# A change to a kernel

A Trainium2 kernel in raw Bass. Each change is traced through the code before it is run; then its result is given, and at the end why.

## The inputs

From the reference program:

~~~python
kernel_name = 'mk_adaln_ffn_d1_seqx_r8_412954'
_drawn_inputs = setup_inputs
def setup_inputs(seed: int=0):
    np.random.seed(seed)
    _w = jnp.asarray
    def _rec_inputs():
        import jax
        import jax.numpy as jnp
        _rk = jax.random.key(seed)
        x = -7.109e-05 + 0.9999 * jax.random.normal(jax.random.fold_in(_rk, 1), (64, 32, 256), jnp.float32)
        _lenS = 32 - jax.random.randint(jax.random.fold_in(_rk, 7), (64,), 0, max(1, 32 // 4) + 1, jnp.int32)
        _lenS2 = 32 - jax.random.randint(jax.random.fold_in(_rk, 8), (64,), 0, max(1, 32 // 4) + 1, jnp.int32)
        itok_B_1_198 = jax.random.randint(jax.random.fold_in(_rk, 11), (64,), 1, 199, jnp.int32)
        return (x, itok_B_1_198)
    x, itok_B_1_198 = _rec_inputs()
    def _L0_cond_setup():
        import jax, jax.numpy as jnp
        import numpy as np
        B, C, T = (128, 32, 256)
        S, D = (200, 32)
        key = jax.random.key(seed)
        k1, k2, k3 = jax.random.split(key, 3)
        x = jax.random.normal(k1, (B, C, T), dtype=jnp.float32)
        conditions = jax.random.randint(k2, (B,), 0, S, dtype=jnp.int64)
        weights = jax.random.normal(k3, (S, C, D), dtype=jnp.float32) / jnp.sqrt(jnp.float32(C))
        return {'x': x, 'conditions': conditions, 'weights': weights}
    _L0_cond_all = _L0_cond_setup()
    _L0_cond_in = {k: v for k, v in _L0_cond_all.items() if k in ('weights',)}
    del _L0_cond_all
    def _L0_ffn_setup():
        import jax, jax.numpy as jnp
        import numpy as np
        H = 256
        I = 176
        E = 8
        K = 2
        B, S = (2, 256)
        key = jax.random.key(seed)
        k0, k1, k2, k3, k4 = jax.random.split(key, 5)
        scale = 1.0 / np.sqrt(H)
        x = jax.random.normal(k0, (B, S, H), dtype=jnp.float32)
        Wr = jax.random.normal(k1, (H, E), dtype=jnp.float32) * scale
        Wg = jax.random.normal(k2, (E, H, I), dtype=jnp.float32) * scale
        Wu = jax.random.normal(k3, (E, H, I), dtype=jnp.float32) * scale
        Wd = jax.random.normal(k4, (E, I, H), dtype=jnp.float32) * (1.0 / np.sqrt(I))
        return {'x': x, 'Wr': Wr, 'Wg': Wg, 'Wu': Wu, 'Wd': Wd}
    _L0_ffn_all = _L0_ffn_setup()
    _L0_ffn_in = {k: v for k, v in _L0_ffn_all.items() if k in ('Wr', 'Wg', 'Wu', 'Wd')}
    del _L0_ffn_all
    return {'x': x, 'itok_B_1_198': itok_B_1_198, 'L0_cond_weights': _L0_cond_in['weights'], 'L0_ffn_Wr': _L0_ffn_in['Wr'], 'L0_ffn_Wg': _L0_ffn_in['Wg'], 'L0_ffn_Wu': _L0_ffn_in['Wu'], 'L0_ffn_Wd': _L0_ffn_in['Wd']}
def setup_inputs(seed=0):
    import zlib
    import numpy as np
    out = dict(_drawn_inputs(seed))
    spreads = {}
    factors = {}
    for name, (base, spread) in spreads.items():
        noise = np.random.default_rng([zlib.crc32(name.encode()), seed]).standard_normal(out[name].shape)
        drawn = base * np.exp(spread * noise) if base else spread * noise
        out[name] = jnp.asarray(drawn.astype(out[name].dtype))
    for name, factor in factors.items():
        out[name] = (out[name] * factor).astype(out[name].dtype)
    return out
~~~

## The kernel

This version passes the check below. Lines that stand in the diff are not repeated here, as marked.

~~~python
from contextlib import ExitStack
import concourse.bass as bass
from concourse import mybir
ALU = mybir.AluOpType
ACT = mybir.ActivationFunctionType
AX_X = mybir.AxisListType.X
F32 = mybir.dt.float32
F32R = mybir.dt.float32r
I32 = mybir.dt.int32
P = 128
DMA = 16
def adaln_ffn_kernel(nc, x, token_id, cond_w, w_router, w_gate, w_up, w_down, out):
    B, C, H = x.shape
    S, _, D = cond_w.shape
    E, _, I = w_gate.shape
    TOK = B * D
    F = E * I
    FT = F // P
    KT = H // P
    NT = 512
    CH = TOK // NT
    G = TOK // P
    GC = NT // P
    Q = P // C
    assert C == D == 32 and F % P == 0 and H % P == 0 and TOK % NT == 0 and E == 8
    WP = 4
    EP = E // WP
    PF = EP * I
    STAGE = 3
    DT = 3
    DP = -(-FT // DT)
# ... lines 32 to 40 stand in the diff
    comb_rows = comb_dram.rearrange("(e g) p -> e (g p)", e=E)
    expert_rows = []
    for j in range(FT):
        rows = []
        for e in range(j * P // I, (j * P + P - 1) // I + 1):
            rows.append((e, max(e * I - j * P, 0), min((e + 1) * I - j * P, P)))
        expert_rows.append(rows)
    def piece_of(j):
        return (j * P + P - 1) // PF
# ... lines 50 to 66 stand in the diff
        wr_stage = sb("wr_stage", [P, KT, E])
        wr_parts = sb("wr_parts", [P, KT, 2 * E], F32R)
        gu_stage = sb("gu_stage", [P, STAGE, 2, KT, PF])
        d_stage = sb("d_stage", [P, DSTAGE, DT, H])
        wg_hi = sb("wg_hi", [P, KT, F], F32R)
        wg_lo = sb("wg_lo", [P, KT, F], F32R)
        wu_hi = sb("wu_hi", [P, KT, F], F32R)
        wu_lo = sb("wu_lo", [P, KT, F], F32R)
        wd_hi = sb("wd_hi", [P, FT, H], F32R)
        wd_lo = sb("wd_lo", [P, FT, H], F32R)
        ident = sb("ident", [P, P])
        rank = sb("rank", [P, E])
        logit = sb("logit", [P, G, 2 * E])
        prob = sb("prob", [P, G, E])
        pick = sb("pick", [P, G, E])
        first = sb("first", [P, G, E])
        left = sb("left", [P, G, E])
        best = sb("best", [P, 6, G])
# ... lines 85 to 114 stand in the diff
        wr_hi_done = sem("wr_hi_done")
        wr_done = sem("wr_done")
        gu_hi_done = sem("gu_hi_done")
        gu_lo_done = sem("gu_lo_done")
# ... lines 119 to 124 stand in the diff
        comb_t_ready = sem("comb_t_ready")
        comb_t_done = sem("comb_t_done")
        gate_ready = sem("gate_ready")
        up_ready = sem("up_ready")
        silu_done = sem("silu_done")
        su_done = sem("su_done")
        hid_done = sem("hid_done")
# ... lines 132 to 137 stand in the diff
        def dist(slot_of, j):
            d = 1
            while slot_of((j - d) % FT) != slot_of(j):
                d += 1
            return d
        def bank_of(j):
            return 2 if j == FT - 1 else j % 2
        def wait_tile(eng, semaphore, c, j):
            if isinstance(c, int):
# ... lines 147 to 157 stand in the diff
                             ).then_inc(x_in[c], DMA)
            def load_gate_up(w):
                if w >= STAGE:
                    sp.wait_ge(gu_hi_done, w - STAGE + 1)
                    sp.wait_ge(gu_lo_done, w - STAGE + 1)
                for n, src in enumerate((w_gate, w_up)):
                    for k in range(KT):
                        dst = gu_stage[:, w % STAGE, n, k, :].rearrange("p (e i) -> p e i", e=EP)
                        sp.dma_start(dst, src[w * EP:(w + 1) * EP, k * P:(k + 1) * P, :]
                                     .rearrange("e p i -> p e i")).then_inc(gu_in[w], DMA)
            def load_down(w):
                if w >= DSTAGE:
                    sp.wait_ge(d_hi_done, w - DSTAGE + 1)
                    sp.wait_ge(d_lo_done, w - DSTAGE + 1)
                n = min(DT, FT - w * DT)
                sp.dma_start(d_stage[:, w % DSTAGE, 0:n, :], wd_v[:, w * DT:w * DT + n, :]
                             ).then_inc(d_in[w], DMA)
            load_gate_up(0)
            load_down(0)
            load_gate_up(1)
            load_gate_up(2)
            load_down(1)
            def broadcast_comb(c, j):
                for e, lo, hi in expert_rows[j]:
                    sp.dma_start(comb_bc[lo:hi, j, :],
                                 comb_rows[e:e + 1, bass.ts(c, NT)].broadcast_to((hi - lo, NT))
                                 ).then_inc(comb_in[j], DMA)
            sp.wait_ge(comb_t_done, 1)
            sp.dma_start(comb_dram, comb_t[:, :]).then_inc(comb_out, DMA)
            sp.wait_ge(comb_out, DMA)
            for j in range(FT):
                broadcast_comb(0, j)
            load_gate_up(3)
            load_down(2)
            load_down(3)
            with sp.Fori(1, CH) as c:
                for j in range(FT):
                    wait_tile(sp, hid_done, c - 1, j)
# ... lines 196 to 215 stand in the diff
                    s = slice(w * PF, (w + 1) * PF)
                    last = pool.tensor_tensor(lo[:, :, s], gu_stage[:, w % STAGE, n, :, :],
                                              hi[:, :, s].bitcast(F32), ALU.subtract)
                last.then_inc(gu_lo_done, 1)
            def low_parts_down(w):
                n = min(DT, FT - w * DT)
                pool.wait_ge(d_hi_done, w + 1)
                s = slice(w * DT, w * DT + n)
                pool.tensor_tensor(wd_lo[:, s, :], d_stage[:, w % DSTAGE, 0:n, :],
                                   wd_hi[:, s, :].bitcast(F32), ALU.subtract).then_inc(d_lo_done, 1)
            for w in range(WP):
                low_parts_gate_up(w)
# ... lines 228 to 240 stand in the diff
                    last = act.activation(hi[:, :, w * PF:(w + 1) * PF], gu_stage[:, w % STAGE, n, :, :],
                                          ACT.Copy)
                last.then_inc(gu_hi_done, 1)
            def high_parts_down(w):
                n = min(DT, FT - w * DT)
# ... lines 246 to 289 stand in the diff
                    activate(c, j)
                    if j == LAG:
# ... lines 292 to 319 stand in the diff
            def low_parts_z(n):
# ... lines 321 to 341 stand in the diff
                instruction.then_inc(route, 1)
                dve.wait_ge(route, step[0])
# ... lines 344 to 355 stand in the diff
            def take_best(of, value, mask):
                routed(dve.reduce_max(best[:, value, :], of, AX_X))
                routed(dve.tensor_tensor(pick[:, :, :], of, per_token(value), ALU.is_equal))
                routed(dve.tensor_tensor(pick[:, :, :], pick[:, :, :], rank_v, ALU.mult))
# ... lines 360 to 407 stand in the diff
                    g = c * GC + i
                    last = pe.matmul(z_bank[n % 4][:, i * P:(i + 1) * P], x_sb[:, g, k * P:(k + 1) * P],
                                     cond_diag[:, g, :, :].rearrange("p q d -> p (q d)"),
                                     start=True, stop=True)
                last.then_inc(z_ready, 1)
            pe.wait_ge(wr_done, 1)
            for g in range(G):
                if g % GC == 0:
# ... lines 416 to 422 stand in the diff
                parts = [(w, z, k) for k in range(KT) for w, z in ((w_hi, z_hi), (w_lo, z_hi), (w_hi, z_lo))]
                for m, (w, z, k) in enumerate(parts):
                    last = pe.matmul(bank_ap, w(k), z_at(z, k), start=(m == 0), stop=(m == len(parts) - 1))
                last.then_inc(done, 1)
            def gate_up(c, j):
# ... lines 428 to 439 stand in the diff
                if j == 0 and not (isinstance(c, int) and c == 0):
                    pe.wait_ge(out_t_done, KT * c)
                for k in range(KT):
                    hs = slice(k * P, (k + 1) * P)
# ... lines 444 to 478 stand in the diff
                    gate_up(c, j)
                    if j < LAG:
                        down(c - 1, FT - LAG + j)
                    else:
                        down(c, j - LAG)
                    if j == 3:
                        transpose_out(c - 1)
            for j in range(FT - LAG, FT):
                down(CH - 1, j)
            transpose_out(CH - 1)
def kernel(x, itok_B_1_198, L0_cond_weights, L0_ffn_Wr, L0_ffn_Wg, L0_ffn_Wu, L0_ffn_Wd):
    import numpy as np
    import concourse.bacc as bacc
    from concourse.bass_utils import run_bass_kernel_spmd
    nc = bacc.Bacc("TRN2", target_bir_lowering=False, num_devices=1)
    inputs = dict(x=x, token_id=itok_B_1_198, cond_w=L0_cond_weights, w_router=L0_ffn_Wr,
                  w_gate=L0_ffn_Wg, w_up=L0_ffn_Wu, w_down=L0_ffn_Wd)
    arrays, args = {}, []
    for name, value in inputs.items():
        a = np.ascontiguousarray(value)
        arrays[name] = a
        args.append(nc.dram_tensor(name, a.shape, mybir.dt.from_np(a.dtype), kind="ExternalInput").ap())
    args.append(nc.dram_tensor("out", arrays["x"].shape, F32, kind="ExternalOutput").ap())
    adaln_ffn_kernel(nc, *args)
    result = run_bass_kernel_spmd(nc, [arrays], core_ids=[0])
    return result.results[0]["out"]
~~~

## The check

Each version is built for the chip and then run in the instruction-level simulator with its race detector on. The run must end, and the outputs must be finite and agree with the reference within bounds. A version can fail by a data race, a semaphore race, a deadlock, NaN or inf, wrong values, a read of memory that it has not written, or a refusal by the build. The simulator fills memory that was never written with NaN and refuses most reads of bytes that still belong to an earlier tile.

## Change 1, to the kernel above

~~~diff
--- before.py
+++ after.py
@@ -32,9 +32,10 @@
     DSTAGE = 2
     HS = 4
     LAG = 2
+    LAG0 = 4
     x_v = x.rearrange("(g q) c t -> (q c) g t", q=Q)
     out_v = out.rearrange("(g q) c t -> (q c) g t", q=Q)
-    cond_rows = cond_w.rearrange("s c d -> (s c) d")
+    cond_rows = cond_w.rearrange("s c d -> s (c d)")
     wr_v = w_router.rearrange("(k p) e -> p k e", p=P)
     wd_v = w_down.rearrange("e i h -> (e i) h").rearrange("(j p) h -> p j h", p=P)
     comb_dram = nc.dram_tensor("comb_dram", [E * G, P], F32, kind="Internal").ap()
@@ -50,17 +51,13 @@
     with ExitStack() as ctx:
         def sb(name, shape, dt=F32):
             return ctx.enter_context(nc.sbuf_tensor(name, shape, dt))
-        def bank(name):
-            return ctx.enter_context(nc.psum_tensor(name, [P, NT], F32))
+        def two_banks(name):
+            return ctx.enter_context(nc.psum_tensor(name, [P, 2, NT], F32))
         def sem(name):
             return ctx.enter_context(nc.semaphore(name))
         x_sb = sb("x_sb", [P, G, H])
-        ids = sb("ids", [P, B], I32)
-        ids_f = sb("ids_f", [P, B])
-        chan = sb("chan", [P, 1], I32)
-        chan_f = sb("chan_f", [P, 1])
-        row_idx = sb("row_idx", [P, G], I32)
-        cond_sb = sb("cond_sb", [P, G, D])
+        ids = sb("ids", [B, 1], I32)
+        row_idx = sb("row_idx", [B, 1], I32)
         cond_diag = sb("cond_diag", [P, G, Q, D])
         z_hi = sb("z_hi", [P, KT, TOK], F32R)
         z_lo = sb("z_lo", [P, KT, TOK], F32R)
@@ -85,30 +82,41 @@
         comb = sb("comb", [P, E, G])
         comb_t = sb("comb_t", [P, P])
         comb_bc = sb("comb_bc", [P, FT, NT])
+        cond_sb = comb_bc[0:B, 0:2, :].rearrange("b s n -> b (s n)")
+        cond_dc = comb_bc[0:B, 2:4, :].rearrange("b s (d c) -> b (s d) c", c=C)
         silu_g = sb("silu_g", [P, 2, NT])
-        hid = sb("hid", [P, 2, NT])
+        hid = sb("hid", [P, HS, NT])
         hid_hi = sb("hid_hi", [P, HS, NT], F32R)
         hid_lo = sb("hid_lo", [P, HS, NT], F32R)
         out_t = sb("out_t", [P, KT, NT])
-        ps_g = [bank("ps_g0"), bank("ps_g1")]
-        ps_u = [bank("ps_u0"), bank("ps_u1")]
-        ps_o = [bank("ps_o0"), bank("ps_o1")]
-        ps_s = [bank("ps_s0"), bank("ps_s1")]
-        gate_bank = [ps_s[0] if j == FT - 1 else ps_g[j % 2] for j in range(FT)]
-        up_bank = [ps_s[1] if j == FT - 1 else ps_u[j % 2] for j in range(FT)]
-        z_bank = [ps_g[0], ps_g[1], ps_u[0], ps_u[1]]
+        ps_g = two_banks("ps_g")
+        ps_u = two_banks("ps_u")
+        ps_o = two_banks("ps_o")
+        ps_s = two_banks("ps_s")
+        gate_bank = [ps_s[:, 0, :] if j == FT - 1 else ps_g[:, j % 2, :] for j in range(FT)]
+        up_bank = [ps_s[:, 1, :] if j == FT - 1 else ps_u[:, j % 2, :] for j in range(FT)]
+        z_bank = [ps_g[:, 0, :], ps_g[:, 1, :], ps_u[:, 0, :], ps_u[:, 1, :]]
+        logit_bank = ps_s[:, 0, 0:G * 2 * E]
+        comb_bank = ps_s[:, 1, 0:P]
+        tr_view = ps_s[:, :, :].rearrange("p k (g t) -> p k g t", g=GC)
+        M = D // Q
+        cond_t = ps_o[:, 0, :].rearrange("p (m b) -> p m b", m=M)
         ids_in = sem("ids_in")
         x_in = [sem(f"x_in{c}") for c in range(CH)]
         wr_in = sem("wr_in")
         gu_in = [sem(f"gu_in{w}") for w in range(WP)]
         d_in = [sem(f"d_in{w}") for w in range(DP)]
-        cond_in = [sem(f"cond_in{c}") for c in range(CH)]
+        cond_in = sem("cond_in")
         comb_out = sem("comb_out")
         comb_in = [sem(f"comb_in{j}") for j in range(FT)]
         stored = sem("stored")
         consts = sem("consts")
-        idx_step = sem("idx_step")
-        diag_done = sem("diag_done")
+        idx_done = sem("idx_done")
+        dc_act = sem("dc_act")
+        dc_dve = sem("dc_dve")
+        cond_t_ready = sem("cond_t_ready")
+        diag_act = sem("diag_act")
+        diag_dve = sem("diag_dve")
         z_ready = sem("z_ready")
         z_hi_done = sem("z_hi_done")
         z_lo_done = sem("z_lo_done")
@@ -119,6 +127,7 @@
         d_hi_done = sem("d_hi_done")
         d_lo_done = sem("d_lo_done")
         logit_ready = sem("logit_ready")
+        logit_done = sem("logit_done")
         route = sem("route")
         exp_done = sem("exp_done")
         comb_ready = sem("comb_ready")
@@ -132,6 +141,7 @@
         hi_done = sem("hi_done")
         lo_done = sem("lo_done")
         down_done = sem("down_done")
+        sum_ready = sem("sum_ready")
         out_t_done = sem("out_t_done")
         tr_ready = sem("tr_ready")
         add_done = sem("add_done")
@@ -147,11 +157,22 @@
                 if c * FT + j + 1 <= 0:
                     return
             eng.wait_ge(semaphore, c * FT + (j + 1))
+        ACT_R = 1
+        def columns_first(copy, half, *how):
+            ds = slice(half * D // 2, (half + 1) * D // 2)
+            src = cond_sb[:, :].rearrange("b (c d) -> b d c", c=C)[:, ds, :]
+            return copy(cond_dc[:, ds, :], src, *how)
+        def diagonal_blocks(copy, rs, *how):
+            for q in range(Q):
+                for r in rs:
+                    src = cond_t[r * C:(r + 1) * C, :, :].rearrange("c m (g q) -> c q g m", q=Q)
+                    dst = cond_diag[q * C:(q + 1) * C, :, q, :].rearrange("c g (m r) -> c r g m", r=Q)
+                    last = copy(dst[:, r, :, :], src[:, q, :, :], *how)
+            return last
         block = ctx.enter_context(nc.Block())
         @block.sync
         def _(sp):
-            sp.dma_start(ids[:, :], token_id.rearrange("(a b) -> a b", a=1).broadcast_to((P, B))
-                         ).then_inc(ids_in, DMA)
+            sp.dma_start(ids[:, :], token_id.rearrange("(b a) -> b a", a=1)).then_inc(ids_in, DMA)
             sp.dma_start(wr_stage[:, :, :], wr_v).then_inc(wr_in, DMA)
             for c in range(CH):
                 sp.dma_start(x_sb[:, c * GC:(c + 1) * GC, :], x_v[:, c * GC:(c + 1) * GC, :]
@@ -196,20 +217,18 @@
                     broadcast_comb(c, j)
         @block.gpsimd
         def _(pool):
-            pool.iota(chan[:, :], pattern=[[0, 1]], base=0, channel_multiplier=1).then_inc(consts, 1)
+            pool.memset(ident[:, :], 0.0).then_inc(consts, 1)
+            pool.wait_ge(consts, 1)
+            pool.affine_select(out=ident[:, :], in_=ident[:, :], compare_op=ALU.not_equal, fill=1.0,
+                               base=0, pattern=[[-1, P]], channel_multiplier=1).then_inc(consts, 1)
+            pool.wait_ge(idx_done, 1)
+            pool.indirect_dma_start(
+                out=cond_sb[:, :], out_offset=None, in_=cond_rows,
+                in_offset=bass.IndirectOffsetOnAxis(ap=row_idx[:, 0:1], axis=0),
+            ).then_inc(cond_in, DMA)
             pool.memset(cond_diag[:, :, :, :], 0.0).then_inc(consts, 1)
-            pool.memset(ident[:, :], 0.0).then_inc(consts, 1)
             for e in range(E):
                 pool.memset(rank[:, e:e + 1], float(E - e)).then_inc(consts, 1)
-            pool.wait_ge(idx_step, 5)
-            for g in range(G):
-                pool.indirect_dma_start(
-                    out=cond_sb[:, g, :], out_offset=None, in_=cond_rows,
-                    in_offset=bass.IndirectOffsetOnAxis(ap=row_idx[:, g:g + 1], axis=0),
-                ).then_inc(cond_in[g // GC], DMA)
-            pool.wait_ge(consts, 3)
-            pool.affine_select(out=ident[:, :], in_=ident[:, :], compare_op=ALU.not_equal, fill=1.0,
-                               base=0, pattern=[[-1, P]], channel_multiplier=1).then_inc(consts, 1)
             def low_parts_gate_up(w):
                 pool.wait_ge(gu_hi_done, w + 1)
                 for n, (hi, lo) in enumerate(((wg_hi, wg_lo), (wu_hi, wu_lo))):
@@ -228,13 +247,6 @@
                 low_parts_down(w)
         @block.scalar
         def _(act):
-            act.wait_ge(wr_in, DMA)
-            act.activation(wr_parts[:, :, 0:E], wr_stage[:, :, :], ACT.Copy).then_inc(wr_hi_done, 1)
-            for n in range(CH * KT):
-                c, k = divmod(n, KT)
-                act.wait_ge(z_ready, n + 1)
-                act.activation(z_hi[:, k, c * NT:(c + 1) * NT], z_bank[n % 4][:, :], ACT.Copy
-                               ).then_inc(z_hi_done, 1)
             def high_parts_gate_up(w):
                 act.wait_ge(gu_in[w], 2 * KT * DMA)
                 for n, hi in enumerate((wg_hi, wu_hi)):
@@ -246,44 +258,61 @@
                 act.wait_ge(d_in[w], DMA)
                 act.activation(wd_hi[:, w * DT:w * DT + n, :], d_stage[:, w % DSTAGE, 0:n, :],
                                ACT.Copy).then_inc(d_hi_done, 1)
-            high_parts_gate_up(0)
+            act.wait_ge(wr_in, DMA)
+            act.activation(wr_parts[:, :, 0:E], wr_stage[:, :, :], ACT.Copy).then_inc(wr_hi_done, 1)
+            act.wait_ge(cond_in, DMA)
+            columns_first(act.activation, 0, ACT.Copy).then_inc(dc_act, 1)
+            act.wait_ge(consts, 3)
+            act.wait_ge(cond_t_ready, 1)
+            diagonal_blocks(act.activation, range(ACT_R), ACT.Copy).then_inc(diag_act, 1)
+            for n in range(CH * KT):
+                c, k = divmod(n, KT)
+                act.wait_ge(z_ready, n + 1)
+                act.activation(z_hi[:, k, c * NT:(c + 1) * NT], z_bank[n % 4], ACT.Copy
+                               ).then_inc(z_hi_done, 1)
+                if n == 3:
+                    high_parts_gate_up(0)
             act.wait_ge(logit_ready, 1)
-            act.activation(logit[:, :, :], ps_s[0][:, 0:G * 2 * E].rearrange("p (g e) -> p g e", g=G),
-                           ACT.Copy).then_inc(exp_done, 1)
-            high_parts_down(0)
+            act.activation(logit[:, :, :], logit_bank.rearrange("p (g e) -> p g e", g=G), ACT.Copy
+                           ).then_inc(logit_done, 1)
+            high_parts_gate_up(1)
             act.wait_ge(route, 3)
             act.activation(prob[:, :, :], left[:, :, :], ACT.Exp).then_inc(exp_done, 1)
-            high_parts_gate_up(1)
-            act.wait_ge(comb_t_ready, 1)
-            act.activation(comb_t[:, :], ps_s[1][:, 0:P], ACT.Copy).then_inc(comb_t_done, 1)
+            high_parts_down(0)
             def activate(c, j):
                 wait_tile(act, gate_ready, c, j)
                 wait_tile(act, su_done, c, j - dist(lambda i: i % 2, j))
-                act.activation(silu_g[:, j % 2, :], gate_bank[j][:, :], ACT.Silu).then_inc(silu_done, 1)
+                act.activation(silu_g[:, j % 2, :], gate_bank[j], ACT.Silu).then_inc(silu_done, 1)
             def split_high(c, j):
                 wait_tile(act, hid_done, c, j)
                 wait_tile(act, down_done, c, j - dist(lambda i: i % HS, j))
-                act.activation(hid_hi[:, j % HS, :], hid[:, j % 2, :], ACT.Copy).then_inc(hi_done, 1)
+                act.activation(hid_hi[:, j % HS, :], hid[:, j % HS, :], ACT.Copy).then_inc(hi_done, 1)
             def evacuate(c):
-                wait_tile(act, down_done, c, FT - 1)
-                act.wait_ge(tr_ready, 2 * c) if not isinstance(c, int) or c > 0 else None
+                if not isinstance(c, int) or c > 0:
+                    act.wait_ge(tr_ready, KT * c)
                 for k in range(KT):
-                    act.activation(out_t[:, k, :], ps_o[k][:, :], ACT.Copy).then_inc(out_t_done, 1)
-            def store(c):
-                act.wait_ge(add_done, 2 * c + 2)
-                act.dma_start(out_v[:, bass.ts(c, GC), :], x_sb[:, bass.ts(c, GC), :]).then_inc(stored, DMA)
+                    if k < KT - 1:
+                        act.wait_ge(sum_ready, (KT - 1) * c + (k + 1))
+                    else:
+                        wait_tile(act, down_done, c, FT - 1)
+                    act.activation(out_t[:, k, :], ps_o[:, k, :], ACT.Copy).then_inc(out_t_done, 1)
+            for j in range(LAG0):
+                activate(0, j)
+                if j == 1:
+                    high_parts_gate_up(2)
+                if j == 2:
+                    high_parts_down(1)
+            act.wait_ge(comb_t_ready, 1)
+            act.activation(comb_t[:, :], comb_bank, ACT.Copy).then_inc(comb_t_done, 1)
             for j in range(FT):
-                activate(0, j)
                 split_high(0, j)
-                if j == 0:
-                    high_parts_gate_up(2)
+                if j + LAG0 < FT:
+                    activate(0, j + LAG0)
                 if j == 1:
-                    high_parts_down(1)
-                if j == 3:
                     high_parts_gate_up(3)
+                if j == 2:
+                    high_parts_down(2)
                 if j == 4:
-                    high_parts_down(2)
-                if j == 6:
                     high_parts_down(3)
             with act.Fori(1, CH) as c:
                 for j in range(FT):
@@ -292,28 +321,20 @@
                         evacuate(c - 1)
                     split_high(c, j)
                     if j == 6:
-                        store(c - 1)
+                        act.wait_ge(add_done, KT * c)
+                        act.dma_start(out_v[:, bass.ds((c - 1) * GC, GC), :],
+                                      x_sb[:, bass.ds((c - 1) * GC, GC), :]).then_inc(stored, DMA)
             evacuate(CH - 1)
-            store(CH - 1)
-            act.wait_ge(stored, CH * DMA)
+            for k in range(KT):
+                act.wait_ge(add_done, KT * (CH - 1) + k + 1)
+                at = slice((CH - 1) * GC, CH * GC), slice(k * P, (k + 1) * P)
+                act.dma_start(out_v[:, at[0], at[1]], x_sb[:, at[0], at[1]]).then_inc(stored, DMA)
+            act.wait_ge(stored, (CH - 1 + KT) * DMA)
         @block.vector
         def _(dve):
             dve.wait_ge(ids_in, DMA)
-            dve.tensor_scalar(ids_f[:, :], ids[:, :], 0.0, float(S - 1), ALU.max, ALU.min).then_inc(idx_step, 1)
-            dve.wait_ge(consts, 1)
-            dve.tensor_copy(chan_f[:, :], chan[:, :]).then_inc(idx_step, 1)
-            dve.wait_ge(idx_step, 2)
-            for q in range(1, Q):
-                s = slice(q * C, (q + 1) * C)
-                last = dve.tensor_scalar(chan_f[s, :], chan_f[s, :], float(-q * C), None, ALU.add)
-            last.then_inc(idx_step, 1)
-            dve.wait_ge(idx_step, 3)
-            ids_v = ids_f[:, :].rearrange("p (g q) -> p q g", q=Q)
-            for q in range(Q):
-                s = slice(q * C, (q + 1) * C)
-                last = dve.tensor_scalar(row_idx[s, :], ids_v[s, q, :], float(C), chan_f[s, 0:1],
-                                         ALU.mult, ALU.add)
-            last.then_inc(idx_step, 2)
+            dve.tensor_scalar(row_idx[:, :], ids[:, :], 0.0, float(S - 1), ALU.max, ALU.min
+                              ).then_inc(idx_done, 1)
             dve.wait_ge(wr_hi_done, 1)
             dve.tensor_tensor(wr_parts[:, :, E:2 * E], wr_stage[:, :, :],
                               wr_parts[:, :, 0:E].bitcast(F32), ALU.subtract).then_inc(wr_done, 1)
@@ -321,21 +342,29 @@
                 c, k = divmod(n, KT)
                 s = slice(c * NT, (c + 1) * NT)
                 dve.wait_ge(z_hi_done, n + 1)
-                dve.tensor_tensor(z_lo[:, k, s], z_bank[n % 4][:, :], z_hi[:, k, s].bitcast(F32),
+                dve.tensor_tensor(z_lo[:, k, s], z_bank[n % 4], z_hi[:, k, s].bitcast(F32),
                                   ALU.subtract).then_inc(z_lo_done, 1)
-            dve.wait_ge(consts, 2)
-            for c in range(CH):
-                dve.wait_ge(cond_in[c], GC * DMA)
-                gs = slice(c * GC, (c + 1) * GC)
-                for q in range(Q):
-                    s = slice(q * C, (q + 1) * C)
-                    last = dve.tensor_copy(cond_diag[s, gs, q, :], cond_sb[s, gs, :])
-                last.then_inc(diag_done, 1)
-                if c > 0:
-                    for k in range(KT):
-                        low_parts_z((c - 1) * KT + k)
-            for k in range(KT):
-                low_parts_z((CH - 1) * KT + k)
+            dve.wait_ge(cond_in, DMA)
+            columns_first(dve.tensor_copy, 1).then_inc(dc_dve, 1)
+            dve.wait_ge(consts, 3)
+            dve.wait_ge(cond_t_ready, 1)
+            diagonal_blocks(dve.tensor_copy, range(ACT_R, Q)).then_inc(diag_dve, 1)
+            for n in range(CH * KT):
+                low_parts_z(n)
+            def gated(c, j):
+                t = hid[:, j % HS, :]
+                wait_tile(dve, silu_done, c, j)
+                wait_tile(dve, up_ready, c, j)
+                wait_tile(dve, lo_done, c, j - dist(lambda i: i % HS, j))
+                dve.tensor_tensor(t, up_bank[j], silu_g[:, j % 2, :], ALU.mult).then_inc(su_done, 1)
+            def combined(c, j):
+                t = hid[:, j % HS, :]
+                wait_tile(dve, su_done, c, j)
+                dve.wait_ge(comb_in[j], (c + 1) * (DMA * len(expert_rows[j])))
+                dve.tensor_tensor(t, t, comb_bc[:, j, :], ALU.mult).then_inc(hid_done, 1)
+                wait_tile(dve, hi_done, c, j)
+                dve.tensor_tensor(hid_lo[:, j % HS, :], t, hid_hi[:, j % HS, :].bitcast(F32),
+                                  ALU.subtract).then_inc(lo_done, 1)
             step = [0]
             def routed(instruction):
                 step[0] += 1
@@ -344,12 +373,12 @@
             def per_token(n):
                 return best[:, n, :].unsqueeze(2).broadcast_to((P, G, E))
             rank_v = rank[:, :].unsqueeze(1).broadcast_to((P, G, E))
-            dve.wait_ge(exp_done, 1)
+            dve.wait_ge(logit_done, 1)
             dve.wait_ge(consts, 3 + E)
             routed(dve.tensor_tensor(prob[:, :, :], logit[:, :, 0:E], logit[:, :, E:2 * E], ALU.add))
             routed(dve.reduce_max(best[:, 0, :], prob[:, :, :], AX_X))
             routed(dve.tensor_tensor(left[:, :, :], prob[:, :, :], per_token(0), ALU.subtract))
-            dve.wait_ge(exp_done, 2)
+            dve.wait_ge(exp_done, 1)
             routed(dve.reduce_sum(best[:, 1, :], prob[:, :, :], AX_X))
             routed(dve.reciprocal(best[:, 2, :], best[:, 1, :]))
             routed(dve.tensor_tensor(prob[:, :, :], prob[:, :, :], per_token(2), ALU.mult))
@@ -360,48 +389,50 @@
                 routed(dve.reduce_max(best[:, 5, :], pick[:, :, :], AX_X))
                 routed(dve.tensor_tensor(mask, pick[:, :, :], per_token(5), ALU.is_equal))
             take_best(prob[:, :, :], 3, first[:, :, :])
+            gated(0, 0)
             routed(dve.scalar_tensor_tensor(left[:, :, :], first[:, :, :], -2.0, prob[:, :, :],
                                             ALU.mult, ALU.add))
             take_best(left[:, :, :], 4, pick[:, :, :])
+            gated(0, 1)
             routed(dve.tensor_tensor(first[:, :, :], first[:, :, :], pick[:, :, :], ALU.add))
             routed(dve.tensor_tensor(best[:, 5, :], best[:, 3, :], best[:, 4, :], ALU.add))
             routed(dve.reciprocal(best[:, 5, :], best[:, 5, :]))
             routed(dve.tensor_tensor(first[:, :, :], first[:, :, :], prob[:, :, :], ALU.mult))
             dve.tensor_tensor(comb[:, :, :].rearrange("p e g -> p g e"), first[:, :, :], per_token(5),
                               ALU.mult).then_inc(comb_ready, 1)
-            def hidden(c, j):
-                t = hid[:, j % 2, :]
-                wait_tile(dve, silu_done, c, j)
-                wait_tile(dve, up_ready, c, j)
-                wait_tile(dve, lo_done, c, j - dist(lambda i: i % 2, j))
-                dve.tensor_tensor(t, up_bank[j][:, :], silu_g[:, j % 2, :], ALU.mult).then_inc(su_done, 1)
-                wait_tile(dve, su_done, c, j)
-                dve.wait_ge(comb_in[j], (c + 1) * (DMA * len(expert_rows[j])))
-                dve.tensor_tensor(t, t, comb_bc[:, j, :], ALU.mult).then_inc(hid_done, 1)
-                wait_tile(dve, hi_done, c, j)
-                dve.tensor_tensor(hid_lo[:, j % HS, :], t, hid_hi[:, j % HS, :].bitcast(F32),
-                                  ALU.subtract).then_inc(lo_done, 1)
             def add_x(c):
-                for b in range(2):
-                    dve.wait_ge(tr_ready, 2 * c + (b + 1))
-                    g = x_sb[:, bass.ds(c * GC + 2 * b, 2), :]
-                    dve.tensor_tensor(g, ps_s[b][:, :].rearrange("p (g t) -> p g t", g=2), g,
-                                      ALU.add).then_inc(add_done, 1)
+                for k in range(KT):
+                    dve.wait_ge(tr_ready, KT * c + (k + 1))
+                    at = x_sb[:, bass.ds(c * GC, GC), k * P:(k + 1) * P]
+                    dve.tensor_tensor(at, tr_view[:, k, :, :], at, ALU.add).then_inc(add_done, 1)
+            for j in range(2, LAG0):
+                gated(0, j)
             for j in range(FT):
-                hidden(0, j)
+                combined(0, j)
+                if j + LAG0 < FT:
+                    gated(0, j + LAG0)
             with dve.Fori(1, CH) as c:
                 for j in range(FT):
-                    hidden(c, j)
+                    gated(c, j)
+                    combined(c, j)
                     if j == 4:
                         add_x(c - 1)
             add_x(CH - 1)
         @block.tensor
         def _(pe):
+            pe.wait_ge(consts, 2)
+            pe.wait_ge(dc_act, 1)
+            pe.wait_ge(dc_dve, 1)
+            for m in range(M):
+                last = pe.matmul(cond_t[:, m, :], cond_dc[:, m * Q:(m + 1) * Q, :].rearrange("b r c -> b (r c)"),
+                                 ident[0:B, 0:B], start=True, stop=True)
+            last.then_inc(cond_t_ready, 1)
+            pe.wait_ge(diag_act, 1)
+            pe.wait_ge(diag_dve, 1)
             for n in range(CH * KT):
                 c, k = divmod(n, KT)
                 if k == 0:
                     pe.wait_ge(x_in[c], DMA)
-                    pe.wait_ge(diag_done, c + 1)
                 if n >= 4:
                     pe.wait_ge(z_lo_done, n - 3)
                 for i in range(GC):
@@ -416,7 +447,7 @@
                     pe.wait_ge(z_lo_done, KT * (g // GC + 1))
                 parts = [(z, k) for z in (z_hi, z_lo) for k in range(KT)]
                 for m, (z, k) in enumerate(parts):
-                    last = pe.matmul(ps_s[0][:, g * 2 * E:(g + 1) * 2 * E], z[:, k, g * P:(g + 1) * P],
+                    last = pe.matmul(logit_bank[:, g * 2 * E:(g + 1) * 2 * E], z[:, k, g * P:(g + 1) * P],
                                      wr_parts[:, k, :], start=(m == 0), stop=(m == len(parts) - 1))
             last.then_inc(logit_ready, 1)
             def product(bank_ap, w_hi, w_lo, z_at, done):
@@ -428,12 +459,12 @@
                 fs = slice(j * P, (j + 1) * P)
                 back = dist(bank_of, j)
                 if j == FT - 1 and not (isinstance(c, int) and c == 0):
-                    pe.wait_ge(add_done, 2 * c)
+                    pe.wait_ge(add_done, KT * c)
                 wait_tile(pe, silu_done, c, j - back)
-                product(gate_bank[j][:, :], lambda k: wg_hi[:, k, fs], lambda k: wg_lo[:, k, fs],
+                product(gate_bank[j], lambda k: wg_hi[:, k, fs], lambda k: wg_lo[:, k, fs],
                         lambda z, k: z[:, k, bass.ts(c, NT)], gate_ready)
                 wait_tile(pe, su_done, c, j - back)
-                product(up_bank[j][:, :], lambda k: wu_hi[:, k, fs], lambda k: wu_lo[:, k, fs],
+                product(up_bank[j], lambda k: wu_hi[:, k, fs], lambda k: wu_lo[:, k, fs],
                         lambda z, k: z[:, k, bass.ts(c, NT)], up_ready)
             def down(c, j):
                 wait_tile(pe, hi_done, c, j)
@@ -444,35 +475,37 @@
                     for w, h, m in ((wd_hi, hid_hi, 0), (wd_lo, hid_hi, 1), (wd_hi, hid_lo, 2)):
                         if k == 0 and m == 2:
                             wait_tile(pe, lo_done, c, j)
-                        last = pe.matmul(ps_o[k][:, :], w[:, j, hs], h[:, j % HS, :],
+                        last = pe.matmul(ps_o[:, k, :], w[:, j, hs], h[:, j % HS, :],
                                          start=(j == 0 and m == 0), stop=(j == FT - 1 and m == 2))
+                    if j == FT - 1 and k < KT - 1:
+                        last.then_inc(sum_ready, 1)
                 last.then_inc(down_done, 1)
             def transpose_out(c):
                 wait_tile(pe, su_done, c, FT - 1)
-                pe.wait_ge(out_t_done, KT * (c + 1))
-                for i in range(GC):
-                    for k in range(KT):
-                        at = (i % 2) * H + k * P
-                        last = pe.transpose(ps_s[i // 2][:, at:at + P], out_t[:, k, i * P:(i + 1) * P],
+                for k in range(KT):
+                    pe.wait_ge(out_t_done, KT * c + (k + 1))
+                    for i in range(GC):
+                        last = pe.transpose(tr_view[:, k, i, :], out_t[:, k, i * P:(i + 1) * P],
                                             ident[:, :])
-                    if i % 2:
-                        last.then_inc(tr_ready, 1)
+                    last.then_inc(tr_ready, 1)
+            done = 0
             for j in range(FT):
                 if j == 0 or piece_of(j) != piece_of(j - 1):
                     pe.wait_ge(gu_lo_done, piece_of(j) + 1)
-                if j == LAG:
+                if j == LAG0 - 1:
                     pe.wait_ge(comb_ready, 1)
-                    pe.wait_ge(consts, 4 + E)
-                    pe.transpose(ps_s[1][:, 0:P], comb[:, :, :].rearrange("p e g -> p (e g)"),
-                                 ident[:, :]).then_inc(comb_t_ready, 1)
+                    pe.transpose(comb_bank, comb[:, :, :].rearrange("p e g -> p (e g)"), ident[:, :]
+                                 ).then_inc(comb_t_ready, 1)
                 if j == FT - 1:
-                    pe.wait_ge(exp_done, 1)
+                    pe.wait_ge(logit_done, 1)
                     pe.wait_ge(comb_t_done, 1)
                 gate_up(0, j)
-                if j >= LAG:
-                    if (j - LAG) % DT == 0:
-                        pe.wait_ge(d_lo_done, (j - LAG) // DT + 1)
-                    down(0, j - LAG)
+                upto = max(j - LAG0 + 1, 2 * (j + 1) - FT - LAG)
+                for i in range(done, upto):
+                    if i % DT == 0:
+                        pe.wait_ge(d_lo_done, i // DT + 1)
+                    down(0, i)
+                done = max(done, upto)
             pe.wait_ge(d_lo_done, DP)
             with pe.Fori(1, CH) as c:
                 for j in range(FT):
~~~

### Trace

1. Hunks. Sizes: B=64, G=16, CH=4, GC=4, Q=4, KT=2, F=1408, FT=11, PF=352, DP=4, M=8.
- H1: `LAG0 = 4`; `cond_rows` becomes [200, 1024].
- H2: `two_banks`; `ids`, `row_idx` become [64,1]; `ids_f`, `chan`, `chan_f`, old `cond_sb` go.
- H3: `cond_sb`, `cond_dc` alias `comb_bc` slots 0:2 and 2:4; `hid` gets 4 slots; views `logit_bank`, `comb_bank`, `tr_view`, `cond_t`; new semaphores.
- H4, H5: `logit_done`, `sum_ready`.
- H6: helpers `columns_first`, `diagonal_blocks`; the `ids` load.
- H7: Pool order: `ident`, one gather, `cond_diag`, `rank`.
- H8 to H10: ACT prologue, lagged chunk 0, `evacuate`, stores.
- - H10 to H13: DVE clamp, `gated`/`combined`, `add_x` per k.
- - H13 to H16: PE `cond_t` matmuls, `sum_ready`, `transpose_out` per k, new `down` schedule.

2. `consts`. The increments are: `ident` memset 1, `affine_select` 1, `cond_diag` memset 1, eight `rank` memsets; total 11 = 3+E. Removed with the old order: `pool.wait_ge(consts, 3)` and PE's `consts, 4 + E`. `affine_select` is ordered behind `pool.wait_ge(consts, 1)`. PE waits for 2, ACT and DVE wait for 3. Can different increments meet these? The `cond_diag` memset issues only after `pool.wait_ge(idx_done, 1)`, which does not prove that `affine_select` finished. The Trainium skill, GPSIMD Engine Reference, says each core serves its own partitions in order and an instruction completes when all eight are done. All these instructions span 128 partitions, so instruction N completes before N+1. Value 2 is `affine_select`, value 3 is the `cond_diag` memset.

3. Index and gather. `tensor_scalar(row_idx, ids, 0.0, 199.0, max, min)` writes int32 directly; values below 2^24 are exact. The gather writes 64 rows of 1024 floats into `comb_bc[0:64, 0:2]`, contiguous, element c·32+d. It is issued from Pool into SBUF, behind `idx_done`.

4. `columns_first`. `cond_dc[b, s*16+d', c]` lies at offset 512s+32d'+c, so it is [b, d, c]. ACT writes d 0:16 (slot 2), DVE d 16:32 (slot 3), both after `cond_in`=16. The halves are disjoint and do not overlap the source slots 0:2.

5. `cond_t` matmul m: the stationary operand is [64, (r c)=128], the moving operand `ident[0:64, 0:64]`. The output is `cond_t[r*32+c, m, b]` = W[id_b, c, 4m+r]. Eight outputs of 64 columns fill 512 columns of `ps_o` bank 0. Each has start=True and nothing accumulates, so cleared bits cost nothing. All 128 partitions are written.

6. `diagonal_blocks`. `dst[:, r]` is `cond_diag[q*32+c, g, q, 4m+r]` and `src[:, q]` is `cond_t[r*32+c, m, 4g+q]`, both [32,16,8]. With b = 4g+q as in `x_v`, the values match. Source and destination start in different quadrants (r against q), both 32-aligned with 32 partitions. The Trainium skill, VectorE: DVE Perf Modes, restricts two SBUF inputs in different quadrants and models single ops with differing starts as merely held; here there is one input, from PSUM. For ACT's shift from quadrant 0 to q the Trainium skill does not say; this stays a build risk.

7. Do ACT and DVE collide on `ps_o` bank 0? Both wait on `cond_t_ready` and read concurrently. ACT takes r=0, partitions 0:32; DVE takes r=1..3, partitions 32:128. The Trainium skill, PSUM — Partial Sum Buffer, says collisions are per bank and quadrant, and that different quadrants ran clean. Their writes to `cond_diag` interleave (d mod 4 = 0 against 1..3) on disjoint 4-byte elements. Both follow the memset through `consts` 3.

8. Reuse of aliased bytes. `broadcast_comb(0, j)` follows `comb_t_done` ← `comb_t_ready` ← PE program order after `cond_t_ready`, `dc_act`, `dc_dve`, and `comb_ready`, which depends on logits, z, diag and `cond_t_ready`. All reads of `cond_sb` and `cond_dc` are complete. `down(0,0)` overwrites `ps_o` after PE's `diag_act` and `diag_dve` waits. `gate_up(0,0)` overwrites z banks; `logit` waits `z_lo_done` up to 8, and `z_lo` waits `z_hi_done`.

9. Deadlock in chunk 0? ACT order: logit copy, `gu_hi(1)`, Exp, `d_hi(0)`, activate 0,1, `gu_hi(2)`, activate 2, `d_hi(1)`, activate 3, `comb_t`. `piece_of`: j 0,1→0; 2,3,4→1; 5,6,7→2; 8,9,10→3.
- PE: gate_up 0 and 1 need `gu_lo_done` 1, from `gu_hi(0)` at n=3. gate_up 2 needs piece 1, `silu_done` 1 and `su_done` 1 (`gated(0,0)`, inside routing, after Exp and activate 0).
- At j=3 PE waits `comb_ready`. DVE needs `gated(0,1)` before it, supplied by activate 1 and gate_up 1. PE then transposes and runs gate_up 3, which needs `su_done` 2.
- ACT activate 2 needs `su_done` 1; activate 3 needs `su_done` 2 and gate 3. `comb_t` follows.
- DVE `gated(0,2)`, `gated(0,3)` need no `comb_in`. Their `lo_done` wait has j−dist <0: dist is 3 for j=0..2 ((j−3)%11 = j+8) and 7 for j=3, so the wait is skipped.
No cycle.

10. `down` schedule. upto = max(j−3, 2j−11): j=4→1, 5→2, 6→3, 7→4, 8→5, 9→7, 10→9. down 0..8 run, leaving 9 and 10 as LAG=2 requires. `down(0,0)` follows gate_up 4 and needs `hi_done` 1; `split_high(0,0)` comes before activate 4 on ACT, and `combined(0,0)` before `gated(0,4)` on DVE. gate_up 6 needs silu 5 and su 5: activate 4 needs su 3, `gated(0,4)` needs `lo_done` 1. `split_high(0,j)` needs `down_done` j−3; for j=4 to 9 `down(j−4)` follows gate_up j, which needs activate j−2, issued earlier, and for j=10 `down(6)` follows gate_up 9. `down(0,8)` needs `split_high(0,8)` ← `down(0,4)`, done at j=8.

11. Late weights. `load_gate_up(3)` needs `gu_lo_done` 1; ACT `gu_hi(3)` sits after activate 5, and PE needs it at j=8. `load_down(2)` needs `d_lo_done` 1. The Pool's tail lines place `low_parts_down` after the four gate/up parts, partly unprinted. If so, `d_lo_done` 1 needs `gu_hi(3)`, which follows activate 5 ← gate_up 5, while PE waits `d_lo_done` 1 at j=4, before gate_up 5.

12. Follow that suspicion. The printed Pool lines are `for w in range(WP):` / `low_parts_gate_up(w)` at 226–227, and the hunk at old line 228 opens with `low_parts_down(w)` at the same indentation, directly before `@block.scalar`. So one loop alternates gate_up(w), down(w); step 11's premise is wrong. The order is gu0, d0, gu1, d1, gu2, d2, gu3, d3.

13. Trace this order. `gu_lo` 2 needs d0, hence `d_hi_done` 1. ACT runs `high_parts_down(0)` after Exp, before any activate; Exp needs route 3 only. Fine. `gu_lo` 3 needs d1: `d_hi(1)` after activate 2, reachable. `gu_lo` 4 needs d2: `d_hi(2)` follows activate 6 ← gate_up 6, needing piece 2 and down 0,1 (`d_lo` 1). `d_lo` 3 is needed at i=6 (j=9). `d_hi(3)` follows activate 8 ← gate_up 8 ← `gu_lo` 4; `load_down(3)` needs `d_lo` 2. All are met.

14. Tail. `sum_ready` gains 1 per chunk; `evacuate` k=0 waits c+1 and, in the last chunk, can read bank 0 while PE writes bank 1. Two `then_inc` fall on different matmuls. Transpose k waits `out_t_done` 2c+k+1, `add_x` k waits `tr_ready`, in separate banks. Stores: 3+2 = 5·16. Steady-state `gated` waits `lo_done` j−dist on four slots, covering ACT's read through `hi_done`. `hid` grows 4 KiB while about 2.5 KiB goes; the total cannot be formed exactly.

15. No certain fault appears. The riskiest new access is the concurrent read of `cond_t`, closed by `range(ACT_R)` against `range(ACT_R, Q)` on disjoint quadrants; partition-shifted copies and SBUF space are residual build risks. The version should pass.

Verdict before the run: it passes the check (chance of passing: 66 in 100).

### Result

The version passed the check.

## Why change 1 passed

A near version failed with a data race:

~~~text
PsumBankConflict: PSUM bank conflict (core 0): DVE READ(ps_s) and the earlier PE WRITE(ps_s) both use PSUM bank 6, partitions 0-31, and nothing orders them: the earlier instruction is PE instruction #927 and engine DVE is only synchronized with PE instructions through #925.
Prior Instruction I-1544 :  PE Matmult out=[dt.float32@ps_s_set+384:[[1024, 128], [1, 128]]] in=[dt.float32@ident_set:[[128, 128], [1, 128]], dt.float32@out_t_set+640:[[1024, 128], [1, 128]]] start_tensor_calc=True stop_tensor_calc=True is_transpose=True tile_size=(128, 128) tile_position=(0, 0) 
[cut]
~~~

From that version to this one:

~~~diff
--- before.py
+++ after.py
@@ -99,5 +99,5 @@
         logit_bank = ps_s[:, 0, 0:G * 2 * E]
         comb_bank = ps_s[:, 1, 0:P]
-        tr_view = ps_s[:, :, :].rearrange("p b (g k t) -> p b g k t", g=2, k=KT)
+        tr_view = ps_s[:, :, :].rearrange("p k (g t) -> p k g t", g=GC)
         M = D // Q
         cond_t = ps_o[:, 0, :].rearrange("p (m b) -> p m b", m=M)
@@ -405,6 +405,5 @@
                     dve.wait_ge(tr_ready, KT * c + (k + 1))
                     at = x_sb[:, bass.ds(c * GC, GC), k * P:(k + 1) * P]
-                    dve.tensor_tensor(at, tr_view[:, :, :, k, :].rearrange("p b g t -> p (b g) t"), at,
-                                      ALU.add).then_inc(add_done, 1)
+                    dve.tensor_tensor(at, tr_view[:, k, :, :], at, ALU.add).then_inc(add_done, 1)
             for j in range(2, LAG0):
                 gated(0, j)
@@ -487,5 +486,5 @@
                     pe.wait_ge(out_t_done, KT * c + (k + 1))
                     for i in range(GC):
-                        last = pe.transpose(tr_view[:, i // 2, i % 2, k, :], out_t[:, k, i * P:(i + 1) * P],
+                        last = pe.transpose(tr_view[:, k, i, :], out_t[:, k, i * P:(i + 1) * P],
                                             ident[:, :])
                     last.then_inc(tr_ready, 1)
~~~

The change makes `add_x` start on half k as soon as `dve.wait_ge(tr_ready, KT * c + (k + 1))` passes; at k=0, PE may still be writing the transposes of k=1. That is safe only if the two halves lie in different banks. The line that ensures it is `rearrange("p k (g t) -> p k g t", g=GC)`: k is the bank index of `ps_s`, and four 128-column transposes fill one 512-column bank. DVE reads bank k only after all its writes, and at k=0 PE's next four writes go to the other bank.

The near version used `"p b (g k t) -> p b g k t"`, so each k spread over both banks. The named PE write sits at `ps_s_set+384` and reads `out_t_set+640`. Offset 640 = 512 + 128 is k=1, i=1; offset 384 = 256 + 128 is `tr_view[:, 0, 1, 1, :]` in the first bank, bank 6 of the message. The DVE read is `add_x` at k=0, which had waited only for the k=0 transposes: DVE's other read of `ps_s`, `up_bank[FT - 1]`, lies in the second bank, and `add_x` at k=1 waits for all the transposes.

The rule comes from the Trainium skill, PSUM — Partial Sum Buffer: two engines collide on one bank and quadrant even at disjoint columns. The message agrees. The version was not run on a chip.

The trace in hindsight. Step 11's premise, "after the four gate/up parts", is false and was withdrawn in step 12: the loop alternates gate/up and down per w. Step 14's "the total cannot be formed exactly" is false too: every `sb` line is printed, and the shapes sum to 208,488 bytes per partition before any padding, under the 208 KiB (212,992 bytes) or so that is usable. Step 6 is loose on "held": the model compares an instruction's start quadrants with those of the instructions before it, not its own source with its own destination. Step 12 read that from lines 226 to 228, all of them printed, the last in the diff, so step 11's "partly unprinted" was wrong as well. Step 14 decided the case: "`add_x` k waits `tr_ready`, in separate banks" is the property the near version lacked, though step 15 ranked the `cond_t` read as riskier. The pass settles, for the build and simulator only, the doubts on ACT's partition-shifted copy (step 6), SBUF space (step 14), the `consts` counts (step 2) and the quadrant-split read (step 7).

To carry over. When a PSUM consumer is changed to start after part of a producer's writes, check that the index the semaphore counts is the bank (or quadrant) index of the PSUM view; disjoint columns in one bank still collide.
